# A change to a kernel

A Trainium2 kernel in raw Bass for eight cores. Each change is traced through the code before it is run; then its result is given, and at the end why.

## The inputs

From the reference program:

~~~python
kernel_name = 'mk_adaln_d1_jaxref_1024_7e81a6'
def setup_inputs(seed: int = 0):
    np.random.seed(seed)
    _w = jnp.asarray
    def _L0_attn_setup():
        import jax, jax.numpy as jnp
        import numpy as np
        K_HEADS = 16
        key = jax.random.key(seed)
        k1, k2 = jax.random.split(key)
        z = jax.random.normal(k1, (2, 2048, 1024), dtype=jnp.float32)
        W_qkv = jax.random.normal(k2, (3072, 1024), dtype=jnp.float32) * (1.0 / np.sqrt(1024))
        return {'z': z, 'W_qkv': W_qkv}
    _L0_attn_in = _L0_attn_setup()
    def _L0_ffn_setup():
        import jax, jax.numpy as jnp
        import numpy as np
        HIDDEN = 1024
        INNER = 4096
        def _weight_quant(w):
            scale = 1.0 / jnp.clip(jnp.mean(jnp.abs(w)), 1e-05)
            wq = jnp.clip(jnp.round(w * scale), -1.0, 1.0) / scale
            return w + jax.lax.stop_gradient(wq - w)
        def _act_quant(x):
            scale = 127.0 / jnp.clip(jnp.max(jnp.abs(x), axis=-1, keepdims=True), 1e-05)
            xq = jnp.clip(jnp.round(x * scale), -128.0, 127.0) / scale
            return x + jax.lax.stop_gradient(xq - x)
        def _bitlinear(x, w):
            return jnp.einsum('bsi,oi->bso', _act_quant(x), _weight_quant(w))
        key = jax.random.key(seed)
        k0, k1, k2, k3 = jax.random.split(key, 4)
        x = jax.random.normal(k0, (4, 2048, HIDDEN), dtype=jnp.float32)
        w_gate = jax.random.normal(k1, (INNER, HIDDEN), dtype=jnp.float32) / np.sqrt(HIDDEN)
        w_up = jax.random.normal(k2, (INNER, HIDDEN), dtype=jnp.float32) / np.sqrt(HIDDEN)
        w_down = jax.random.normal(k3, (HIDDEN, INNER), dtype=jnp.float32) / np.sqrt(INNER)
        return {'x': x, 'w_gate': w_gate, 'w_up': w_up, 'w_down': w_down}
    _L0_ffn_in = _L0_ffn_setup()
    _L0_c = _w((lambda *s: np.random.randn(*s).astype(np.float32) * 0.05)(8, 1024))
    _L0_wmod = _w((lambda *s: np.random.randn(*s).astype(np.float32) * 0.05)(1024, 6 * 1024) * (1024 ** -0.5))
    _d = {
        "L0_attn_z": _L0_attn_in["z"],
        "L0_attn_W_qkv": _L0_attn_in["W_qkv"],
        "L0_ffn_w_gate": _L0_ffn_in["w_gate"],
        "L0_ffn_w_up": _L0_ffn_in["w_up"],
        "L0_ffn_w_down": _L0_ffn_in["w_down"],
        "L0_c": _L0_c,
        "L0_wmod": _L0_wmod,
    }
    _x0 = _d["L0_attn_z"]
    _d["L0_attn_z"] = jax.random.normal(jax.random.fold_in(jax.random.key(seed), 1), (8, 2048, 1024), dtype=_x0.dtype)
    del _x0
    return _d
~~~

## The kernel

This version passes the check below. Parts that the changes do not touch are left out, as marked.

~~~python
import numpy as np
import concourse.bass as bass
import concourse.mybir as mybir
from collections import defaultdict, deque, namedtuple
from concourse.bass_utils import run_bass_kernel_spmd
F32 = mybir.dt.float32
BF16 = mybir.dt.bfloat16
I32 = mybir.dt.int32
FP8 = mybir.dt.float8e4
AF = mybir.ActivationFunctionType
ALU = mybir.AluOpType
AX = mybir.AxisListType.X
D, T, NH, DH, NI = 1024, 2048, 16, 64, 4096
NP = NH // 2
NDB = D // 128
RND = 1.5 * 2.0 ** 23
EPS = 1e-5
ROOT = float(127 << 22)
INV_ROOT = float(0x5f3759df)
TOP = 320.0
BANK_GAP = 4
SUM_GAP = 3
NPT = 6
LAST = 32 * 16
NV = 4
# ... lines 26 to 33 stand in the diff
    def __init__(self):
        self.slots = []
        self.jobs = []
        self.jid = {}
        self.nth = {}
        self.proj = defaultdict(list)
        self.av = defaultdict(list)
        self.div = defaultdict(list)
        self.add = defaultdict(list)
        self.x2 = defaultdict(list)
# ... lines 44 to 47 left out
        self.use = {}
        self.sqi = {}
        self.uses = [0] * 4
        self.piece = {}
# ... lines 52 to 55 left out
    def make_sets(self):
        self.sets = {}
        last, n = [None] * 3, 0
# ... lines 59 to 63 left out
        for kind, g in phases:
            for i in range(16 if kind == "A" else 2):
                self.sets[(kind, g, i)] = (n % 3, last[n % 3])
                last[n % 3] = (kind, g, i)
                n += 1
    def bank(self, b):
        self.uses[b] += 1
        return b, self.uses[b]
    def job(self, kind, a, b, c, n, cost, bank):
        j = len(self.jobs)
        self.jobs.append(Job(kind, a, b, c, n, cost, *self.bank(bank)))
        self.jid[(kind, a, b, c)] = j
        if kind == "qk":
            self.sqi[(a, b, c)] = len(self.sqi)
        return j
# ... lines 79 to 94 stand in the diff
        free_at = [0.0, 0.0]
        scaled = set()
        def put(kind, a, b, c, first=False):
            n, cost = size[kind]
            (queue.appendleft if first else queue.append)((kind, a, b, c, n, cost))
            st["due"] += n * cost
            if kind == "qk":
                st["due"] += 1.0
        def free_bank(force):
            busy = None if st["cur"] is None else self.jobs[st["cur"]].bank
# ... lines 105 to 113 left out
        def one(slot, force):
# ... lines 115 to 129 left out
            J = self.jobs[j]
# ... lines 131 to 191 left out
        def tick(slot, step, lead, gap):
            for _ in range(len(later)):
                when, what = later.popleft()
# ... lines 195 to 224 left out
        side, qside, ready, x2 = deque(), deque(), set(), set()
# ... lines 226 to 263 left out
        while avs:
# ... lines 265 to 273 left out
            while avs and avs[0] // 16 * 16 + AV_FIRST + AV_STEP * (avs[0] % 16) <= s and avs[0] <= s - 2:
                a = avs.popleft()
                self.av[slot].append(a)
                if a % 16 == 15:
# ... lines 278 to 282 left out
                    self.add[at].append(g)
                    at = ("s", s + 5) if g < 31 else ("end",)
                    self.x2[at].append(("store", g))
                    if g + 2 < 32:
                        self.x2[("s", s + 8)].append(("load", g + 2))
            if s < LAST:
                run(slot, min(max(st["due"] / max(1, 15 - kt), 1.0), 2.0))
            if s >= 29 * 16 and 28 in x2 and not queue and not sums and st["cur"] is None:
                if not began:
                    began = True
                    st["one"] = True
                    norm2(0)
                if side:
# ... lines 296 to 303 stand in the diff
        while side:
            ln_stages(("end",))
        hooks = [0]
        def hook_a(slot, rate):
# ... lines 308 to 355 left out
    def wait_ge(self, sem, count):
        if self.seen.get(sem.name, 0) < count:
            self.eng.wait_ge(sem, count)
            self.seen[sem.name] = count
def build_nc():
    nc = bass.Bass("TRN2", target_bir_lowering=False)
    plan = Plan()
    def din(name, shape, dt=F32):
        return nc.dram_tensor(name, shape, dt, kind="ExternalInput").ap()
# ... lines 365 to 377 left out
    x2_d = nc.dram_tensor("x2d", [T, D], F32, kind="Internal").ap()
    row_d = nc.dram_tensor("rowd", [4, D], F32, kind="Internal").ap()
# ... lines 380 to 389 left out
    cst = at("cst_s", 1.5, [128, 4], F32)
    modv = at("modv", 1.53125, [128, 48], F32)
    avec = at("avec", 1.71875, [128, 8], F32)
    bvec = at("bvec", 1.75, [128, 8], F32)
    gav = at("gav", 1.78125, [128, 8], F32)
    gbv = at("gbv", 1.8125, [128, 8], F32)
# ... lines 396 to 401 left out
    rstd = at("rstd", 2.6875, [128, 48], F32)
    macc = at("macc", 206, [128, 96], F32)
    mstat = at("mstat", 2.34375, [128, 12], F32)
    nkm = at("nkm", 2.40625, [128, 16], F32)
# ... lines 406 to 411 left out
    xin = [at("xin%d" % i, (o, o, 145, 173)[i // 4] + 16 * (i // 4 == 1) + 4 * (i % 4),
# ... lines 413 to 418 left out
    hA = at("hA", o, [128, NDB * T], BF16)
    o = 99
    Vt = [at("Vt%d" % i, o + 4.5 * i, [128, 32 * VP], BF16) for i in range(NV)]
    gaB = at("gaB", o + 18, [128, 1024], F32)
    Kz = [[at("Kz%d%d" % (i, h), o + 24 + 8 * i + 4 * h, [128, T], BF16) for h in range(2)]
          for i in range(2)]
    Qz = [[at("Qz%d%d" % (i, h), o + 40 + 2 * i + h, [128, 512], BF16) for h in range(2)]
# ... lines 426 to 438 left out
    yrt = at("yrt", o + 4, [128, 512], F32)
# ... lines 440 to 469 left out
    def bankS(i):
        return psS[:, i * 512:(i + 1) * 512]
# ... lines 472 to 485 left out
    sem = nc.alloc_semaphore
    d_const, d_const2, d_c = sem("d_const"), sem("d_const2"), sem("d_c")
    d_x = [sem("d_x%d" % i) for i in range(16)]
    d_wm = [sem("d_wm%d" % i) for i in range(16)]
    d_wqk = [sem("d_wqk%d" % i) for i in range(2)]
    d_wv = sem("d_wv")
    d_stg = [sem("d_stg%d" % i) for i in range(NSTG)]
    d_td = [sem("d_td%d" % i) for i in range(2)]
    d_xr = [sem("d_xr%d" % i) for i in range(2)]
    d_x2 = [sem("d_x2_%d" % i) for i in range(2)]
    d_x2n = sem("d_x2n")
    d_row = [sem("d_row%d" % i) for i in range(4)]
    d_rowl = [sem("d_rowl%d" % i) for i in range(4)]
    d_dt = [sem("d_dt%d" % i) for i in range(4)]
    d_xo = [sem("d_xo%d" % i) for i in range(4)]
    d_out = [sem("d_out%d" % i) for i in range(4)]
    pe_turn, pe_proj, pe_score, pe_av = sem("pe_turn"), sem("pe_proj"), sem("pe_score"), sem("pe_av")
# ... lines 503 to 512 stand in the diff
    km_done, div_done, x2_done = sem("km_done"), sem("div_done"), sem("x2_done")
    sum_done, scale_done = sem("sum_done"), sem("scale_done")
    ln_r, ln_max, ln_rnd, dg_done = sem("ln_r"), sem("ln_max"), sem("ln_rnd"), sem("dg_done")
    v_ty, v_gup, v_mab, v_comb, v_dg2, v_vq, v_ot = (
        sem("v_ty"), sem("v_gup"), sem("v_mab"), sem("v_comb"), sem("v_dg2"), sem("v_vq"), sem("v_ot"))
    own_g = sem("own_g")
    fills, x_normp, q_done, p1_done, xo_done = (
        sem("fills"), sem("x_normp"), sem("q_done"), sem("p1_done"), sem("xo_done"))
    aff, siz = sem("aff"), sem("siz")
    stg_free = [sem("stg_free%d" % i) for i in range(NSTG)]
    jobs, jid, nth = plan.jobs, plan.jid, plan.nth
    def k_ready(c, n):
        J = jobs[jid[("qk", c, 1, n)]]
        return out[J.bank], J.use
    def v_ready(c, u):
        J = jobs[jid[("v", c // 2, u, 0)]]
        return out[J.bank], J.use
    def wm_slot(k):
        return k if k < 16 else k % 6
    def wm_count(k):
        return 16 * sum(wm_slot(i) == wm_slot(k) for i in range(k + 1))
    def wm_before(k):
        return max([i + 1 for i in range(k) if wm_slot(i) == wm_slot(k)], default=0)
# ... lines 536 to 554 stand in the diff
                                       xin[t][:, db * 128:(db + 1) * 128], ident)
                ins.then_inc(pe_turn, 1)
        def take(b, use):
            if use > 1:
                pe.wait_ge(out[b], use - 1)
        def proj(j, i0, i1):
            J = jobs[j]
            bank = bankP(J.bank)
            if J.kind == "qk":
                c, w, n = J.a, J.b, J.c
                if i0 == 0:
                    pe.wait_ge(d_wqk[c % 2], 16 * (c // 2 + 1))
                    take(J.bank, J.use)
                wt = wqk[c % 2]
                for i in range(i0, i1):
                    ins = te.matmul(bank, wt[:, (w * 8 + i) * 128:(w * 8 + i + 1) * 128],
                                    hA[:, i * T + n * 512:i * T + (n + 1) * 512],
                                    start=(i == 0), stop=(i == 7))
            elif J.kind == "nm":
                sq = plan.sqi[(J.a, J.b, J.c)]
                pe.wait_ge(act_sq, sq + 1)
                take(J.bank, J.use)
                ins = te.matmul(bank, bswap, sqn[sq % 2], start=True, stop=True)
            elif J.kind == "v":
                p, u = J.a, J.b
                if i0 == 0:
                    pe.wait_ge(d_wv, 16 * (p + 1))
                    take(J.bank, J.use)
                for i in range(i0, i1):
                    k, db = i // 8, i % 8
                    kt = 2 * u + k
                    ins = te.matmul(bank[:, k * 256:(k + 1) * 256],
                                    hA[:, db * T + kt * 128:db * T + (kt + 1) * 128],
                                    wv[:, db * 256:(db + 1) * 256],
                                    start=(db == 0), stop=(db == 7))
            else:
                pe.wait_ge(sum_done, J.a + 1)
                take(J.bank, J.use)
                ins = te.matmul(bank[:, 0:1], onesf, mstat[:, 4 * J.a + 2:4 * J.a + 3],
                                start=True, stop=True)
            if i1 == J.n:
                ins.then_inc(pe_proj, 1)
        def scores(s):
            g, kt = s // 16, s % 16
            c, q = g // 4, g % 4
            b = s % 2
            if s >= 2:
# ... lines 602 to 607 stand in the diff
            ins.then_inc(pe_score, 1)
        def weigh(a):
            g, kt = a // 16, a % 16
            c = g // 4
            if kt == 0:
# ... lines 613 to 618 left out
            for hd in range(2):
                vo = (kt * 2 + hd) * VP
                for t in range(4):
                    ins = te.matmul((psA, psD)[hd][:, t * 65:(t + 1) * 65],
# ... lines 623 to 625 left out
            ins.then_inc(pe_av, 1)
        def norm2(g, stage):
            if stage[:4] == "turn":
# ... lines 629 to 631 left out
                for k in range(8):
                    ins = te.transpose(psT[:, k * 128:(k + 1) * 128],
                                       hb[:, k * 128:(k + 1) * 128], identb)
                ins.then_inc(pe_lnT, 1)
            elif stage == "spread":
                take(*plan.use[("spread", g)])
                pe.wait_ge(dg_done, g + 1)
                for k in range(2):
                    ins = te.matmul(bankP(0)[:, k * 128:(k + 1) * 128], onesf,
                                    dg1[:, k * 128:(k + 1) * 128], start=True, stop=True)
                ins.then_inc(pe_lnS, 1)
        def quant(g, stage):
            if stage == "maxT":
                take(*plan.use[("qmaxT", g)])
                pe.wait_ge(v_comb, g + 1)
                for k in range(2):
                    ins = te.transpose(bankP(1)[:, k * 128:(k + 1) * 128],
                                       mab1[:, k * 128:(k + 1) * 128], ident)
                ins.then_inc(pe_qT, 1)
            elif stage == "spread":
                take(*plan.use[("qspread", g)])
                pe.wait_ge(v_dg2, g + 1)
                for k in range(2):
                    ins = te.matmul(bankP(1)[:, k * 128:(k + 1) * 128], onesf,
# ... lines 656 to 664 left out
        def emptied(kind, g, i, second):
            b, last = plan.sets[(kind, g, i)]
# ... lines 667 to 675 left out
        def gate_up(g):
            pe.wait_ge(out[0], plan.use[("turn1", g)][1])
            for i in range(16):
                gate, up = pair_of("A", g, i)
                if g == 0:
                    for m in range(2):
                        sb, use = plan.piece[("tern", m, 2 * i + 1)]
                        pe.wait_ge(stg_free[sb], use)
                emptied("A", g, i, 0)
                for o_ in range(2):
                    for db in range(8):
                        w = ((2 * i + o_) * 8 + db) * 128
                        ins = te.matmul(gate[:, o_ * 256:(o_ + 1) * 256], tg[:, w:w + 128],
                                        hq[g % 2][:, db * 256:(db + 1) * 256],
                                        start=(db == 0), stop=(db == 7))
                ins.then_inc(pe_gate, 1)
                emptied("A", g, i, 1)
                for o_ in range(2):
                    for db in range(8):
                        w = ((2 * i + o_) * 8 + db) * 128
                        ins = te.matmul(up[:, o_ * 256:(o_ + 1) * 256], tu[:, w:w + 128],
                                        hq[g % 2][:, db * 256:(db + 1) * 256],
                                        start=(db == 0), stop=(db == 7))
                ins.then_inc(pe_up, 1)
                between(("A", g, i))
        def down(g):
            gqb = gq[g % 2]
            for dh in range(2):
                for ch in range(4):
                    d = 8 * g + 4 * dh + ch
                    for tt in range(2):
                        bank = pair_of("C", g, dh)[tt]
# ... lines 708 to 710 left out
                        for o_ in range(8):
# ... lines 712 to 715 left out
                            ins = te.matmul(bank, gqb[:, at_:at_ + 128],
                                            dt8[d % 4][:, o_ * 512:(o_ + 1) * 512],
                                            start=(oc == 0), stop=(oc == 31))
                        ins.then_inc(pe_down, 1)
                        if g < 7:
# ... lines 721 to 742 stand in the diff
            if s < LAST:
                for piece in plan.proj[("g", s)]:
                    proj(*piece)
                scores(s)
            for a in plan.av[slot]:
                weigh(a)
            for piece in plan.proj[slot]:
                proj(*piece)
# ... lines 751 to 767 left out
    def scalar_program():
        act, se = View(nc.scalar), nc.scalar
        def spread_out(x):
            var4 = bass.AP(bnm.tensor, 1, [[8, 128], [2, 4]])
# ... lines 772 to 784 stand in the diff
                sq = plan.sqi[(J.a, J.b, J.c)]
                act.wait_ge(pe_proj, nth[j])
                if sq >= 2:
                    before = [k for k, i in plan.sqi.items() if i == sq - 2][0]
                    act.wait_ge(pe_proj, nth[jid[("nm",) + before]])
                se.activation(sqn[sq % 2], bankP(J.bank), AF.Square).then_inc(act_sq, 1)
        def squared(slot):
            for j, i0, i1 in plan.proj[slot]:
                if i1 == jobs[j].n:
                    squares(j)
# ... lines 795 to 802 left out
        def quant(g, stage):
            if stage[0] == "q":
                i = int(stage[1:])
                act.wait_ge(v_vq, 16 * g + i + 1)
                se.activation(vq[i % 2], vq[i % 2], AF.Identity, bias=cst[:, 1:2]).then_inc(act_off, 1)
                act.wait_ge(act_off, 16 * g + i + 1)
                se.activation(gq[g % 2][:, i * 1024:i * 1024 + 512], vq[i % 2], AF.Identity,
                              bias=cst[:, 2:3]).then_inc(act_gq, 1)
        def between(slot):
# ... lines 812 to 815 left out
            for kind, m, k in plan.parts[slot]:
                if kind == "p2" and (slot[0] != "s" or slot[1] >= LAST):
                    b, use = plan.piece[("tern", m, k)]
# ... lines 819 to 824 left out
        def gate_up(g):
            def size_of(i):
                act.wait_ge(v_gup, 16 * g + i + 1)
                se.activation(sg[i % 3], gup[g % 2][:, i * 512:(i + 1) * 512],
                              AF.Abs).then_inc(act_abs, 1)
            for i in range(16):
                act.wait_ge(v_ty, 16 * g + i + 1)
                se.activation(sg[i % 3], sg[i % 3], AF.Silu).then_inc(act_silu, 1)
# ... lines 833 to 835 left out
            size_of(15)
        se.dma_start(out=cst, in_=cst_d).then_inc(d_const, 16)
        se.dma_start(out=ident, in_=identf_d).then_inc(d_const, 16)
        act.wait_ge(d_const, 32)
# ... lines 840 to 860 stand in the diff
                squared(("g", s))
                act.wait_ge(pe_score, s + 1)
                if s >= NPT:
                    act.wait_ge(pe_av, s - NPT + 1)
                se.activation(PT[s % NPT], psS[:, (s % 2) * 1024:(s % 2 + 1) * 1024], AF.Exp,
                              scale=0.125).then_inc(act_exp, 1)
            squared(slot)
# ... lines 868 to 882 left out
    def vector_program():
        dve, ve = View(nc.vector), nc.vector
        own = [0]
        def then(ins):
            ins.then_inc(own_v, 1)
            own[0] += 1
        def wait_own():
            dve.wait_ge(own_v, own[0])
        def mod_dot(k):
            dve.wait_ge(d_wm[wm_slot(k)], wm_count(k))
            dve.wait_ge(silu_c, 1)
            dve.wait_ge(mod_done, k)
            ve.scalar_tensor_tensor(mjunk, wm[wm_slot(k)], 1.0, cB, ALU.mult, ALU.mult,
                                    accum_out=modv[:, k:k + 1]).then_inc(mod_done, 1)
        def gate_vec(dst, col, done):
            src = modv[:, col:col + 8]
            tq, uq = gtmp[:, 0:8], gtmp[:, 8:16]
            dve.wait_ge(mod_done, col + 8)
            ve.tensor_scalar(tq, src, 0.25, None, ALU.max)
            ve.tensor_scalar(uq, src, -0.25, None, ALU.min)
            then(ve.tensor_scalar(dst, src, 0.0, None, ALU.is_ge))
            wait_own()
            then(ve.tensor_sub(tq, tq, uq))
            wait_own()
# ... lines 907 to 914 stand in the diff
                then(ve.bn_stats(bns[:, i * 12 + 6:i * 12 + 12], xs[:, 512:1024]))
                wait_own()
# ... lines 917 to 923 stand in the diff
            dve.wait_ge(x_sd, n + 1)
            then(ve.reciprocal(r[:, 4:8], r[:, 0:4]))
# ... lines 926 to 931 stand in the diff
            for _ in range(3):
                wait_own()
                then(ve.tensor_mul(t, y, y))
                wait_own()
                then(ve.scalar_tensor_tensor(t, t, -0.5, v, ALU.mult, ALU.mult))
                wait_own()
                then(ve.scalar_tensor_tensor(y, t, 1.5, y, ALU.add, ALU.mult))
        def take_out(j):
            J = jobs[j]
            bank = bankP(J.bank)
            if J.kind == "qk":
# ... lines 943 to 946 left out
                else:
                    dst = [Qz[(4 * c + n) % 3][h][half(h), :] for h in range(2)]
# ... lines 949 to 951 left out
                    dve.wait_ge(pe_score, behind + 1)
                dve.wait_ge(fills, 8)
                ve.tensor_copy(dst[0], bank[half(0), :])
                ve.tensor_copy(dst[1], bank[half(1), :]).then_inc(out[J.bank], 1)
            elif J.kind == "nm":
                c, w, n = J.a, J.b, J.c
                dve.wait_ge(pe_proj, nth[j])
                dve.wait_ge(q_done, sum(jobs[i].kind == "nm" and not jobs[i].b for i in range(j)))
                if w:
                    ve.reduce_max(nkm[:, n:n + 1], bank, axis=AX).then_inc(out[J.bank], 1)
                    if n == 3:
                        dve.wait_ge(out[J.bank], J.use)
                        then(ve.reduce_max(nkm[:, 4:5], nkm[:, 0:4], axis=AX))
                        wait_own()
                        then(ve.tensor_scalar(nkm[:, 5:6].bitcast(I32), nkm[:, 4:5].bitcast(I32),
                                              0.5, ROOT, ALU.mult, ALU.add))
                        wait_own()
                        ve.tensor_scalar(nkm[:, 6 + c % 2:7 + c % 2], nkm[:, 5:6], -1.0, None,
                                         ALU.mult).then_inc(km_done, 1)
                else:
                    ve.tensor_scalar(yrt.bitcast(I32), bank.bitcast(I32), 0.5, ROOT,
                                     ALU.mult, ALU.add).then_inc(out[J.bank], 1)
            elif J.kind == "v":
                p, u = J.a, J.b
                dve.wait_ge(pe_proj, nth[j])
                dve.wait_ge(fills, 8)
                for i in range(2):
# ... lines 979 to 983 left out
                    src = bank.rearrange("p (k j h e) -> p k j h e", k=2, j=2, h=2)[:, :, i, :, :]
                    if p:
                        dve.wait_ge(d_rowl[0], 16)
                        gate = gaB[:, c * 128:(c + 1) * 128].rearrange("p (h e) -> p h e", h=2)
                        ins = ve.tensor_tensor(dst, src, gate.unsqueeze(1).broadcast_to(
                            [128, 2, 2, 64]), ALU.mult)
                    else:
                        ins = ve.tensor_copy(dst, src)
                ins.then_inc(out[J.bank], 1)
            else:
                ms = mstat[:, 4 * J.a:4 * J.a + 4]
                dve.wait_ge(pe_proj, nth[j])
# ... lines 996 to 999 left out
        def taken_out(slot):
            for j, i0, i1 in plan.proj[slot]:
                if i1 == jobs[j].n:
                    take_out(j)
# ... lines 1004 to 1012 left out
        def norm2(g, stage):
            t = int(stage[-1]) if stage[-1].isdigit() else 0
            x = x2n[:, t * 1024:(t + 1) * 1024]
            bank = bankP(0)
# ... lines 1017 to 1051 left out
            elif stage == "alpha":
# ... lines 1053 to 1058 left out
                for k in range(2):
                    ins = ve.tensor_scalar(dg1[:, k * 128:(k + 1) * 128], ident, sc1[:, 2 + k:3 + k],
# ... lines 1061 to 1108 left out
        def background(slot):
            for kind, m, k in plan.parts[slot]:
                if kind == "mean":
                    b, use = plan.piece[("mean", m, k)]
# ... lines 1113 to 1115 left out
                elif kind == "sum":
                    b, use = plan.piece[("mean", m, 31)]
# ... lines 1118 to 1126 left out
                elif kind == "p2" and slot[0] == "s" and slot[1] < LAST:
                    b, use = plan.piece[("tern", m, k)]
# ... lines 1129 to 1142 left out
        def gate_up(g):
# ... lines 1144 to 1162 left out
            for i in range(16):
                dve.wait_ge(pe_gate, 16 * g + i + 1)
                dve.wait_ge(out[0], plan.use[("spread", g)][1])
                dve.wait_ge(v_mab, 16 * g + (i - 2 if i > 2 else 0))
                ve.tensor_tensor(
                    sg[i % 3].rearrange("p (o t) -> p o t", o=2),
                    pair_of("A", g, i)[0].rearrange("p (o t) -> p o t", o=2), bc3(alB[g % 2], 2),
                    ALU.mult).then_inc(v_ty, 1)
# ... lines 1171 to 1178 left out
        def down(g):
            for dh in range(2):
                for i in range(8):
                    if i >= 6:
# ... lines 1183 to 1185 left out
                        dve.wait_ge(own_v, gm_at[g])
                        dve.wait_ge(d_rowl[3], 16)
                        if n >= 2:
                            dve.wait_ge(xo_done, n - 1)
                        ve.scalar_tensor_tensor(
                            ot[n % 2], pair_of("C", g, dh)[tt],
                            sc2[:, 4 + 2 * (g % 2) + tt:5 + 2 * (g % 2) + tt],
# ... lines 1193 to 1217 stand in the diff
            mod_dot(k)
        gate_vec(gav, 16, gav_done)
        for slot in steps:
            s = slot[1]
            if s < LAST:
                taken_out(("g", s))
            for g in plan.div[slot]:
                divide(g)
            taken_out(slot)
# ... lines 1227 to 1244 left out
    def gpsimd_program():
        pool, ge = View(nc.gpsimd), nc.gpsimd
        rows = {"tern": 0, "own": 0, "q": 0, "x2": 0}
        def load_wqk(c):
            if c >= 2:
                pool.wait_ge(pe_proj, nth[jid[("qk", c - 2, 0, 3)]])
            ge.dma_start(out=wqk[c % 2], in_=wqk_d[c * 128:(c + 1) * 128, :]).then_inc(d_wqk[c % 2], 16)
        def load_wv(p):
            if p:
                pool.wait_ge(pe_proj, nth[jid[("v", p - 1, 7, 0)]])
            ge.dma_start(out=wv, in_=wv_d[p * 128:(p + 1) * 128, :]).then_inc(d_wv, 16)
        def shift_rows(slot):
            for j, i0, i1 in plan.proj[slot]:
                J = jobs[j]
                if J.kind == "nm" and not J.b and i1 == J.n:
                    c, n = J.a, J.c
                    col = nkm[:, 6 + c % 2:7 + c % 2]
                    qz = Qz[(4 * c + n) % 3]
                    pool.wait_ge(out[J.bank], J.use)
                    pool.wait_ge(km_done, c + 1)
# ... lines 1265 to 1272 stand in the diff
                                     ALU.mult, ALU.add).then_inc(q_done, 1)
                    rows["q"] += 1
        def add_residual(g):
            b = g % 2
            c = g // 4
            pool.wait_ge(div_done, g + 1)
            pool.wait_ge(d_rowl[0], 16)
            pool.wait_ge(q_done, rows["q"])
            if c < 2:
                r3 = Rt.rearrange("p (t e) -> p t e", t=4)
                ge.tensor_tensor(r3, r3, bc4(gaB[:, c * 128:(c + 1) * 128]),
                                 ALU.mult).then_inc(own_g, 1)
                rows["own"] += 1
                pool.wait_ge(own_g, rows["own"])
            pool.wait_ge(d_xr[b], 16 * (g // 2 + 1))
            ge.tensor_tensor(xr[b], xr[b], Rt, ALU.add).then_inc(x2_done, 1)
            rows["x2"] += 1
        def norm2(g, stage):
            t = int(stage[-1]) if stage[-1].isdigit() else 0
            x = x2n[:, t * 1024:(t + 1) * 1024]
            if stage[:4] == "unit":
                pool.wait_ge(ln_r, g + 1)
                pool.wait_ge(q_done, rows["q"])
                ge.tensor_scalar(x, x, lnr[:, t:t + 1], lnr[:, 2 + t:3 + t], ALU.mult,
                                 ALU.add).then_inc(own_g, 1)
                rows["own"] += 1
            elif stage[:3] == "mul":
                pool.wait_ge(own_g, rows["own"])
                pool.wait_ge(d_rowl[1], 16)
                ge.tensor_tensor(x, x, bB, ALU.mult).then_inc(own_g, 1)
                rows["own"] += 1
                mul_at[t] = rows["own"]
            elif stage[:3] == "add":
                pool.wait_ge(own_g, mul_at[t])
# ... lines 1307 to 1312 left out
        def background(slot):
            for kind, m, k in plan.parts[slot]:
                if kind == "p1":
                    b, use = plan.piece[("tern", m, k)]
                    pool.wait_ge(d_stg[b], 16 * use)
                    pool.wait_ge(scale_done, m + 1)
                    pool.wait_ge(q_done, rows["q"])
                    ge.tensor_scalar(stg[b], stg[b], mstat[:, 4 * m + 1:4 * m + 2], RND,
                                     ALU.mult, ALU.add).then_inc(own_g, 1)
                    rows["own"] += 1
                    pool.wait_ge(own_g, rows["own"])
# ... lines 1324 to 1331 left out
        def add_out(n):
            pool.wait_ge(v_ot, n + 1)
            pool.wait_ge(d_xo[n % 4], 16 * (n // 4 + 1))
            ge.tensor_tensor(xo[n % 4], xo[n % 4], ot[n % 2], ALU.add).then_inc(xo_done, 1)
        for i in range(NV):
            ge.memset(Vt[i], 1.0)
        for i in range(3):
            for h in range(2):
                ge.memset(Qz[i][h], 0.0)
        for i in range(2):
            for h in range(2):
                ge.memset(Kz[i][h], 0.0).then_inc(fills, 1)
                pool.wait_ge(fills, 4 * i + 2 * h + 1)
# ... lines 1345 to 1363 stand in the diff
                c, q = s // 64, s // 16 % 4
                shift_rows(("g", s))
                if q == 3 and c + 2 < NP:
                    load_wqk(c + 2)
# ... lines 1368 to 1373 stand in the diff
                norm2(g, stage)
            background(slot)
        for g in plan.add[("end",)]:
            add_residual(g)
# ... lines 1378 to 1396 left out
    def sync_program():
        sp, sy = View(nc.sync), nc.sync
        def x_load(t):
            sy.dma_start(out=xin[t], in_=x_d[t * 128:(t + 1) * 128, :]).then_inc(d_x[t], 16)
        def mod_load(k):
            b = wm_slot(k)
            sp.wait_ge(mod_done, wm_before(k))
            sy.dma_start(out=wm[b], in_=wmod_d[k * 128:(k + 1) * 128, :]).then_inc(d_wm[b], 16)
# ... lines 1405 to 1418 stand in the diff
            b = g % 2
            c, q = g // 4, g % 4
            sp.wait_ge(d_x2[b], 16 * (g // 2))
            sy.dma_start(out=xr[b].rearrange("p (t e) -> p t e", t=4),
                         in_=block(x_d, c, q)).then_inc(d_xr[b], 16)
        def store_x2(g):
            b = g % 2
            c, q = g // 4, g % 4
            sp.wait_ge(x2_done, g + 1)
            sy.dma_start(out=block(x2_d, c, q),
# ... lines 1429 to 1435 stand in the diff
                sp.wait_ge(pe_proj, nth[jid[("qk", 7, 0, 3)]])
                if g == 0:
                    load_row(1)
                sp.wait_ge(d_x2[last % 2], 16 * (last // 2 + 1))
                if g:
                    sp.wait_ge(ln_rnd, 2 * g)
                src = bass.AP(x2_d.tensor, g * 256 * D, [[D, 128], [128 * D, 2], [1, D]])
                sy.dma_start(out=x2n.rearrange("p (t e) -> p t e", t=2), in_=src).then_inc(d_x2n, 16)
                if g == 0:
                    load_row(2)
                    load_row(3)
        def background(slot):
            for kind, m, k in plan.parts[slot]:
                if kind == "p2" and m == 2:
                    b, use = plan.piece[("tern", m, k)]
                    sp.wait_ge(stg_free[b], use)
                    sy.dma_start(out=td_d[:, k * 1024:(k + 1) * 1024],
                                 in_=tdo[k % 2]).then_inc(d_td[k % 2], 16)
            for kind, m, k in plan.loads[slot]:
                if kind == "mod":
                    mod_load(k)
                else:
                    b, use = plan.piece[(kind, m, k)]
                    sp.wait_ge(pe_turn, 32)
                    if b == 4:
                        sp.wait_ge(mod_done, 16)
                    if use > 1:
                        sp.wait_ge(stg_free[b], use - 1)
                    src = (wg_d, wu_d, wd_d)[m]
                    sy.dma_start(out=stg[b], in_=src[:, k * 1024:(k + 1) * 1024]).then_inc(d_stg[b], 16)
# ... lines 1466 to 1469 left out
        def down_loads(n):
# ... lines 1471 to 1485 left out
            sp.wait_ge(d_out[b], 16 * (n // 4))
            if n == 3:
                for i in range(2):
                    sp.wait_ge(d_td[i], 16 * 16)
# ... lines 1490 to 1493 left out
        def store(n):
            sp.wait_ge(xo_done, n + 1)
            sy.dma_start(out=out_block(out_d, n), in_=xo[n % 4]).then_inc(d_out[n % 4], 16)
        def down(g):
            for dp in range(4):
                if dp < 3:
                    down_loads(4 * g + dp + 1)
                if dp == 2:
                    store(4 * g)
                    store(4 * g + 1)
# ... lines 1504 to 1507 left out
            store(4 * g + 2)
            store(4 * g + 3)
        sy.dma_start(out=cB, in_=bass.AP(c_d.tensor, 0, [[0, 128], [1, D]])).then_inc(d_c, 16)
        for t in range(4):
            x_load(t)
        for k in range(16):
            mod_load(k)
        for t in range(4, 8):
# ... lines 1516 to 1522 stand in the diff
            mod_load(k)
        load_xr(0)
        load_xr(1)
        for k in range(22, 24):
# ... lines 1527 to 1546 left out
        for b in range(4):
            sp.wait_ge(d_out[b], 16 * 8)
# ... lines 1549 to 1556 left out
def kernel(L0_attn_z, L0_attn_W_qkv, L0_ffn_w_gate, L0_ffn_w_up, L0_ffn_w_down,
# ... lines 1558 to 1578 left out
    shared = {
# ... lines 1580 to 1583 left out
        "cst": np.tile(np.array([[EPS, RND, -RND, 0.0]], f32), (128, 1)),
# ... lines 1585 to 1597 left out
~~~

## The check

Each version is built for the chip and then run in the instruction-level simulator with its race detector on. The run must end, and the outputs must be finite and agree with the reference within bounds. A version can fail by a data race, a semaphore race, a deadlock, NaN or inf, wrong values, a read of memory that it has not written, or a refusal by the build. The simulator fills memory that was never written with NaN and refuses most reads of bytes that still belong to an earlier tile.

## Change 1, to the kernel above

~~~diff
--- before.py
+++ after.py
@@ -26,8 +26,7 @@
 NSTG = 6
 DVE_RATE, POOL_RATE, LEAD, GAP = 0.62, 0.75, 8, 5
 VP = 72
-ON_POOL = (1, 2, 3)
-ON_ACT = (range(8), range(8), range(8), (1, 3, 4, 5, 7))
+ON_ACT = ((0, 2, 3, 5, 6), (0, 1, 3, 4, 6, 7), range(8), (0, 2, 4, 6))
 AV_FIRST, AV_STEP = 4.0, 0.9
 Job = namedtuple("Job", "kind a b c n cost bank use")
 class Plan:
@@ -79,16 +78,16 @@
     def finished(self, j):
         self.nth[j] = len(self.nth) + 1
     def make(self):
-        order = [("qk", 0, 1, 0), ("v", 0, 0, 0), ("v", 0, 1, 0),
-                 ("qk", 0, 1, 1), ("nm", 0, 1, 0), ("v", 0, 2, 0), ("v", 0, 3, 0),
-                 ("qk", 0, 1, 2), ("nm", 0, 1, 1), ("v", 0, 4, 0), ("v", 0, 5, 0),
-                 ("qk", 0, 1, 3), ("nm", 0, 1, 2), ("v", 0, 6, 0), ("nm", 0, 1, 3),
-                 ("qk", 0, 0, 0), ("v", 0, 7, 0), ("nm", 0, 0, 0)]
+        order = [(0, "qk", 0, 1, 0), (0, "qk", 0, 0, 0), (0, "v", 0, 0, 0), (0, "v", 0, 1, 0),
+                 (1, "qk", 0, 1, 1), (1, "nm", 0, 1, 0), (1, "nm", 0, 0, 0),
+                 (2, "v", 0, 2, 0), (2, "v", 0, 3, 0),
+                 (3, "qk", 0, 1, 2), (3, "nm", 0, 1, 1), (3, "v", 0, 4, 0), (3, "v", 0, 5, 0),
+                 (4, "qk", 0, 1, 3), (4, "nm", 0, 1, 2), (4, "v", 0, 6, 0), (4, "nm", 0, 1, 3),
+                 (4, "v", 0, 7, 0)]
         size = {"qk": (8, 1.0), "nm": (1, 1.0), "v": (16, 0.5), "sc": (1, 0.5)}
-        for j, o in enumerate(order):
+        for j, (phase, *o) in enumerate(order):
             self.job(*o, *size[o[0]], j % 4)
-            self.proj[("P", (0, 0, 0, 1, 1, 1, 1, 2, 2, 2, 2, 3, 3, 3, 3, 3, 3, 3)[j])].append(
-                (j, 0, self.jobs[j].n))
+            self.proj[("P", phase)].append((j, 0, self.jobs[j].n))
             self.finished(j)
         queue, sums = deque(), deque()
         st = {"cur": None, "at": 0, "due": 0.0, "one": False, "now": 0}
@@ -296,8 +295,6 @@
                     ln_stages(slot)
             tick(slot, s, LEAD, GAP)
             step += 1
-        self.x2[("s", 5)].append(("row", 0))
-        self.x2[("s", 8)].append(("rowload", 0))
         for table in (self.x2, self.add):
             for slot in [k for k in table if k[0] == "s" and k[1] >= step]:
                 table[("end",)][:0] = table.pop(slot)
@@ -503,10 +500,10 @@
     pe_lnT, pe_lnS = sem("pe_lnT"), sem("pe_lnS")
     pe_gate, pe_up, pe_down = sem("pe_gate"), sem("pe_up"), sem("pe_down")
     pe_qT, pe_qS = sem("pe_qT"), sem("pe_qS")
-    silu_c, x_sd, x_norm0, act_turn = sem("silu_c"), sem("x_sd"), sem("x_norm0"), sem("act_turn")
+    silu_c, x_sd, x_norma, act_turn = sem("silu_c"), sem("x_sd"), sem("x_norma"), sem("act_turn")
     act_sq, act_exp = sem("act_sq"), sem("act_exp")
     act_silu, act_abs, act_off, act_gq = sem("act_silu"), sem("act_abs"), sem("act_off"), sem("act_gq")
-    own_v = sem("own_v")
+    own_v, x_normv, row_v = sem("own_v"), sem("x_normv"), sem("row_v")
     x_var, x_stat, turn_v, avec_done = sem("x_var"), sem("x_stat"), sem("turn_v"), sem("avec_done")
     mod_done, gav_done, gbv_done, vb_done = sem("mod_done"), sem("gav_done"), sem("gbv_done"), sem("vb_done")
     out = [sem("out%d" % i) for i in range(4)]
@@ -536,19 +533,19 @@
     steps = plan.slots
     def tensor_program():
         pe, te = View(nc.tensor), nc.tensor
+        def turned(n, last):
+            pe.wait_ge(act_turn, sum(len(ON_ACT[i]) for i in range(n)) +
+                       sum(i in ON_ACT[n] for i in range(last + 1)))
+            pe.wait_ge(turn_v, sum(8 - len(ON_ACT[i]) for i in range(n)) +
+                       sum(i not in ON_ACT[n] for i in range(last + 1)))
         def turn(n):
-            if n == 0:
-                pe.wait_ge(x_norm0, 4)
-            else:
-                pe.wait_ge(x_normp, 4 * n)
+            pe.wait_ge(x_norma, (4, 6, 8, 8)[n])
+            pe.wait_ge(x_normp, (0, 2, 4, 6)[n])
+            pe.wait_ge(x_normv, (0, 0, 0, 2)[n])
             for db in range(8):
                 b = db % 4
                 if 8 * n + db >= 4:
-                    p = 8 * n + db - 4
-                    if p // 8 < 3 or p % 8 in ON_ACT[3]:
-                        pe.wait_ge(act_turn, min(p, 24) + sum(i < p % 8 for i in ON_ACT[3]) * (p >= 24) + 1)
-                    else:
-                        pe.wait_ge(turn_v, sum(i not in ON_ACT[3] for i in range(p % 8)) + 1)
+                    turned((8 * n + db - 4) // 8, (db - 4) % 8)
                 for i in range(4):
                     t = n * 4 + i
                     ins = te.transpose(bankS(b)[:, i * 128:(i + 1) * 128],
@@ -602,6 +599,7 @@
                 pe.wait_ge(act_exp, s - 1)
             pe.wait_ge(*k_ready(c, kt // 4))
             pe.wait_ge(q_done, 4 * c + q + 1)
+            pe.wait_ge(row_v, 1)
             for hd in range(2):
                 ins = te.matmul(bankS(2 * b + hd), Kz[c % 2][hd][:, kt * 128:(kt + 1) * 128],
                                 Qz[g % 3][hd], start=True, stop=True)
@@ -721,22 +719,22 @@
                             between(("C", g, 8 * dh + 2 * ch + tt))
         pe.wait_ge(d_const, 32)
         turn(0)
-        pe.wait_ge(act_turn, 8)
+        turned(0, 7)
         for piece in plan.proj[("P", 0)]:
             proj(*piece)
         turn(1)
+        turned(1, 7)
+        pe.wait_ge(d_const2, 48)
+        for phase in (1, 2):
+            for piece in plan.proj[("P", phase)]:
+                proj(*piece)
         turn(2)
-        pe.wait_ge(act_turn, 16)
-        pe.wait_ge(d_const2, 48)
-        for piece in plan.proj[("P", 1)]:
+        turned(2, 7)
+        for piece in plan.proj[("P", 3)]:
             proj(*piece)
         turn(3)
-        pe.wait_ge(act_turn, 24)
-        for piece in plan.proj[("P", 2)]:
-            proj(*piece)
-        pe.wait_ge(act_turn, 29)
-        pe.wait_ge(turn_v, 3)
-        for piece in plan.proj[("P", 3)]:
+        turned(3, 7)
+        for piece in plan.proj[("P", 4)]:
             proj(*piece)
         for slot in steps:
             s = slot[1]
@@ -772,13 +770,19 @@
             act.wait_ge(x_var, x + 1)
             se.activation(rstd[:, 12 * x:12 * x + 4], var4, AF.Sqrt,
                           bias=cst[:, 0:1]).then_inc(x_sd, 1)
-        def turned(n):
-            for db in ON_ACT[n]:
+        def turned(n, dbs):
+            for db in dbs:
                 act.wait_ge(pe_turn, 8 * n + db + 1)
                 act.wait_ge(avec_done, 1)
                 se.activation(hA[:, db * T + n * 512:db * T + (n + 1) * 512], bankS(db % 4),
                               AF.Identity, scale=avec[:, db:db + 1],
                               bias=modv[:, db:db + 1]).then_inc(act_turn, 1)
+        def normalise(n, tiles):
+            act.wait_ge(x_stat, n + 1)
+            for i in tiles:
+                xs = xin[4 * n + i]
+                se.activation(xs, xs, AF.Identity, scale=rstd[:, 12 * n + 4 + i:12 * n + 5 + i],
+                              bias=rstd[:, 12 * n + 8 + i:12 * n + 9 + i]).then_inc(x_norma, 1)
         def squares(j):
             J = jobs[j]
             if J.kind == "qk":
@@ -840,21 +844,22 @@
         act.wait_ge(d_c, 16)
         se.activation(cB, cB, AF.Silu).then_inc(silu_c, 1)
         spread_out(0)
-        act.wait_ge(x_stat, 1)
-        for i in range(4):
-            se.activation(xin[i], xin[i], AF.Identity, scale=rstd[:, 4 + i:5 + i],
-                          bias=rstd[:, 8 + i:9 + i]).then_inc(x_norm0, 1)
-        turned(0)
+        normalise(0, range(4))
+        turned(0, ON_ACT[0])
         spread_out(1)
+        normalise(1, (0, 1))
+        squared(("P", 0))
+        turned(1, ON_ACT[1])
         spread_out(2)
-        squared(("P", 0))
-        turned(1)
+        normalise(2, (0, 1))
+        squared(("P", 1))
+        turned(2, range(4))
         spread_out(3)
-        turned(2)
-        squared(("P", 1))
-        turned(3)
-        squared(("P", 2))
+        turned(2, range(4, 8))
+        turned(3, ON_ACT[3])
+        se.activation(nkm[:, 14:15], cst[:, 3:4], AF.Exp)
         squared(("P", 3))
+        squared(("P", 4))
         for slot in steps:
             s = slot[1]
             if s < LAST:
@@ -907,8 +912,8 @@
             then(ve.tensor_mul(dst, dst, tq))
             wait_own()
             ve.tensor_add(dst, dst, uq).then_inc(done, 1)
-        def stats(n):
-            for i in range(4):
+        def stats(n, tiles):
+            for i in tiles:
                 xs = xin[n * 4 + i]
                 dve.wait_ge(d_x[n * 4 + i], 16)
                 ve.bn_stats(bns[:, i * 12:i * 12 + 6], xs[:, 0:512])
@@ -917,7 +922,9 @@
                 if n and i == 0:
                     dve.wait_ge(x_sd, n)
                 ins = ve.bn_aggr(bnm[:, 2 * i:2 * i + 2], bns[:, i * 12:i * 12 + 12])
-            ins.then_inc(x_var, 1)
+                if i == 3:
+                    ins.then_inc(x_var, 1)
+        def deviation(n):
             mu4 = bass.AP(bnm.tensor, 0, [[8, 128], [2, 4]])
             r = rstd[:, 12 * n:12 * n + 12]
             dve.wait_ge(x_var, n + 1)
@@ -926,6 +933,14 @@
             wait_own()
             ve.scalar_tensor_tensor(r[:, 8:12], mu4, -1.0, r[:, 4:8], ALU.mult,
                                     ALU.mult).then_inc(x_stat, 1)
+        def turned(n):
+            for db in range(8):
+                if db not in ON_ACT[n]:
+                    dve.wait_ge(pe_turn, 8 * n + db + 1)
+                    dve.wait_ge(avec_done, 1)
+                    ve.tensor_scalar(hA[:, db * T + n * 512:db * T + (n + 1) * 512],
+                                     bankS(db % 4), avec[:, db:db + 1], modv[:, db:db + 1],
+                                     ALU.mult, ALU.add).then_inc(turn_v, 1)
         def root_newton(y, v, t):
             then(ve.tensor_scalar(y.bitcast(I32), v.bitcast(I32), -0.5, INV_ROOT,
                                   ALU.mult, ALU.add))
@@ -1193,25 +1208,36 @@
                             gbB[:, dh * 512:(dh + 1) * 512], ALU.mult, ALU.mult).then_inc(v_ot, 1)
                     if g < 7:
                         between(("C", g, 8 * dh + i))
-        stats(0)
+        stats(0, range(4))
+        deviation(0)
         for k in range(16):
             mod_dot(k)
         dve.wait_ge(mod_done, 16)
         ve.tensor_scalar(avec, modv[:, 8:16], 1.0, None, ALU.add).then_inc(avec_done, 1)
-        stats(1)
-        stats(2)
+        turned(0)
+        stats(1, range(4))
+        deviation(1)
         taken_out(("P", 0))
-        stats(3)
+        stats(2, (0, 1))
+        turned(1)
+        stats(2, (2, 3))
+        deviation(2)
         taken_out(("P", 1))
-        for db in range(8):
-            if db not in ON_ACT[3]:
-                dve.wait_ge(pe_turn, 24 + db + 1)
-                dve.wait_ge(avec_done, 1)
-                ve.tensor_scalar(hA[:, db * T + 1536:db * T + 2048], bankS(db % 4),
-                                 avec[:, db:db + 1], modv[:, db:db + 1], ALU.mult,
-                                 ALU.add).then_inc(turn_v, 1)
+        stats(3, range(4))
+        deviation(3)
+        for i in (2, 3):
+            xs = xin[12 + i]
+            dve.wait_ge(x_stat, 4)
+            ve.tensor_scalar(xs, xs, rstd[:, 40 + i:41 + i], rstd[:, 44 + i:45 + i], ALU.mult,
+                             ALU.add).then_inc(x_normv, 1)
         taken_out(("P", 2))
+        turned(3)
         taken_out(("P", 3))
+        taken_out(("P", 4))
+        dve.wait_ge(out[jobs[jid[("nm", 0, 0, 0)]].bank], jobs[jid[("nm", 0, 0, 0)]].use)
+        dve.wait_ge(km_done, 1)
+        ve.tensor_scalar(Qz[0][1][0:1, :], yrt[0:1, :], nkm[0:1, 6:7], TOP, ALU.mult,
+                         ALU.add).then_inc(row_v, 1)
         dve.wait_ge(d_const, 32)
         dve.wait_ge(d_const2, 48)
         for k in range(16, 24):
@@ -1265,8 +1291,13 @@
                     pool.wait_ge(p1_done, rows["tern"])
                     pool.wait_ge(x2_done, rows["x2"])
                     pool.wait_ge(q_done, rows["q"])
-                    ge.tensor_scalar(qz[0][64:65, :], yrt[64:65, :], col[64:65, :], TOP,
-                                     ALU.mult, ALU.add).then_inc(own_g, 1)
+                    ins = ge.tensor_scalar(qz[0][64:65, :], yrt[64:65, :], col[64:65, :], TOP,
+                                           ALU.mult, ALU.add)
+                    if c == 0 and n == 0:
+                        ins.then_inc(q_done, 1)
+                        rows["q"] += 1
+                        continue
+                    ins.then_inc(own_g, 1)
                     rows["own"] += 1
                     pool.wait_ge(own_g, rows["own"])
                     ge.tensor_scalar(qz[1][0:1, :], yrt[0:1, :], col[0:1, :], TOP,
@@ -1345,19 +1376,20 @@
                 row = 64 * (1 - h)
                 ge.memset(Kz[i][h][row:row + 1, :], 1.0).then_inc(fills, 1)
                 pool.wait_ge(fills, 4 * i + 2 * h + 2)
-        pool.wait_ge(d_wm[9], 16)
+        pool.wait_ge(d_wm[12], 16)
         load_wqk(0)
+        pool.wait_ge(d_wm[15], 16)
         load_wv(0)
-        for n in range(1, 4):
-            if n == 1:
-                load_wqk(1)
+        for n, tiles in ((1, (2, 3)), (2, (2, 3)), (3, (0, 1))):
             pool.wait_ge(x_stat, n + 1)
-            for i in range(4):
+            for i in tiles:
                 xs = xin[n * 4 + i]
                 ge.tensor_scalar(xs, xs, rstd[:, 12 * n + 4 + i:12 * n + 5 + i],
                                  rstd[:, 12 * n + 8 + i:12 * n + 9 + i], ALU.mult,
                                  ALU.add).then_inc(x_normp, 1)
-        shift_rows(("P", 3))
+            if n == 2:
+                load_wqk(1)
+        shift_rows(("P", 1))
         for slot in steps:
             s = slot[1]
             if s < LAST and s % 16 == 0:
@@ -1368,6 +1400,14 @@
                 if q == 0 and c % 2 == 0 and c + 2 < NP:
                     load_wv((c + 2) // 2)
             shift_rows(slot)
+            if s == 11:
+                pool.wait_ge(gav_done, 1)
+                ge.dma_start(out=bass.AP(row_d.tensor, 0, [[8, 128], [1, 8]]),
+                             in_=gav).then_inc(d_row[0], 16)
+            elif s == 13:
+                pool.wait_ge(d_row[0], 16)
+                ge.dma_start(out=gaB, in_=bass.AP(row_d.tensor, 0, [[0, 128], [1, D]])).then_inc(
+                    d_rowl[0], 16)
             for g in plan.add[slot]:
                 add_residual(g)
             for g, stage in plan.ln[slot]:
@@ -1405,14 +1445,13 @@
         def block(dram, c, q):
             return bass.AP(dram.tensor, q * 512 * D + c * 128, [[D, 128], [128 * D, 4], [1, 128]])
         def store_row(k):
-            sp.wait_ge(*((gav_done, 1), (vb_done, 1), (mod_done, 32), (gbv_done, 1))[k])
-            src = (gav, bvec, modv[:, 24:32], gbv)[k]
+            sp.wait_ge(*((vb_done, 1), (mod_done, 32), (gbv_done, 1))[k - 1])
+            src = (bvec, modv[:, 24:32], gbv)[k - 1]
             sy.dma_start(out=bass.AP(row_d.tensor, k * D, [[8, 128], [1, 8]]),
                          in_=src).then_inc(d_row[k], 16)
         def load_row(k):
             sp.wait_ge(d_row[k], 16)
-            if k:
-                sp.wait_ge(pe_proj, nth[jid[("qk", 7, 0, 3)]])
+            sp.wait_ge(pe_proj, nth[jid[("qk", 7, 0, 3)]])
             sy.dma_start(out=rowB[k], in_=bass.AP(row_d.tensor, k * D, [[0, 128], [1, D]])).then_inc(
                 d_rowl[k], 16)
         def load_xr(g):
@@ -1429,7 +1468,7 @@
                          in_=xr[b].rearrange("p (t e) -> p t e", t=4)).then_inc(d_x2[b], 16)
         def residual(slot):
             for what, g in plan.x2[slot]:
-                {"store": store_x2, "load": load_xr, "row": store_row, "rowload": load_row}[what](g)
+                {"store": store_x2, "load": load_xr, "row": store_row}[what](g)
         def norm2(g, stage):
             if stage == "load":
                 last = 28 + g // 2
@@ -1516,7 +1555,7 @@
             x_load(t)
         for dst, src in ((identb, identb_d), (bswap, bswap_d), (onesf, onesf_d)):
             sy.dma_start(out=dst, in_=src).then_inc(d_const2, 16)
-        sp.wait_ge(d_wm[12], 16)
+        sp.wait_ge(d_wm[6], 16)
         for t in range(8, 16):
             x_load(t)
         for k in range(16, 22):
~~~

### Trace

1. The hunks, in the diff's order.
   - `ON_POOL` is dropped and `ON_ACT` is now four lists of 5, 6, 8 and 4 entries.
   - `order` gains a phase field. `("nm",0,0,0)` moves from index 17 to index 6, `("qk",0,0,0)` from 15 to 1, and banks stay `j % 4`.
   - The `row` and `rowload` entries for row 0 leave `plan.x2`.
   - Semaphores: `x_norm0` becomes `x_norma`; `x_normv` and `row_v` are new.
   - Tensor: `turned(n, last)`, new waits in `turn`, `row_v` in `scores`, five phases.
   - Scalar: `normalise`, split `turned`, a dummy Exp into `nkm[:, 14:15]`.
   - Vector: `stats`/`deviation` split, `turned`, two `xin` tiles normalised, a row of `Qz[0][1]` written.
   - Pool: for `c == 0 and n == 0` only row 64 is written, then `q_done`; the load waits change; tiles (2,3), (2,3), (0,1); `shift_rows(("P", 1))`; row 0 is stored and loaded at s = 11 and 13.
   - Sync: rows 1 to 3 only, and `d_wm[6]` in place of `d_wm[12]`.

2. Normalisation counts. Scalar handles 4, 2, 2 and 0 tiles, so the totals are 4, 6, 8, 8. Pool handles 0, 2, 2, 2, totals 0, 2, 4, 6. Vector handles 2 for n = 3. These match the three tuples in `turn`. Vector reads `rstd[:, 40+i]`, which equals 12·3+4+i. Every tile is covered once.

3. Turn counts. Vector takes db 1, 4, 7 for n = 0, db 2, 5 for n = 1, none for n = 2, and db 1, 3, 5, 7 for n = 3. For n = 1, db = 0 the tensor side calls `turned(0, 4)`, giving `act_turn >= 3` (db 0, 2, 3) and `turn_v >= 2` (db 1, 4). Bank 0 last held n = 0, db 4, which is vector's second. The reuse is closed. `turned(3, 7)` asks for 23 and 9, the full totals.

4. Jobs and banks by hand: 0 qk K0 (b0), 1 qk Q0 (b1), 2 v0 (b2), 3 v1 (b3), 4 qk K1 (b0), 5 nm K0 (b1), 6 nm Q0 (b2), 7 v2 (b3), 8 v3 (b0), 9 qk K2 (b1), 10 nm K1 (b2), 11 v4 (b3), 12 v5 (b0), 13 qk K3 (b1), 14 nm K2 (b2), 15 v6 (b3), 16 nm K3 (b0), 17 v7 (b1). `sqi` gives K0 0, Q0 1, K1 2, K2 3, K3 4. The nm of K0 needs `act_sq >= 1`, which comes from `squared(("P", 0))`. The nm of K1 needs 3, from `squared(("P", 1))`. The square of K1 waits for job 5, which tensor issues in phase 1 without needing that square. No cycle arises there.

5. Does moving the Q0 norm ahead of three of the K norms meet any count taken over job order? `take_out` for every nm job, K or Q, runs
   `dve.wait_ge(q_done, sum(jobs[i].kind == "nm" and not jobs[i].b for i in range(j)))`
   before `if w:`. The field `b` is `w`, so the term counts Q norms with a smaller index. Job 5: range(5) holds none, so 0. Job 6: range(6) holds none, so 0. Job 10 (nm K1): range(10) holds job 6, so 1. Jobs 14 and 16 also get 1. In the old order the Q norm was job 17, so all four K norms waited for 0.

6. Who raises `q_done` to 1? The printed increments are both in Pool's `shift_rows`. The first to run is in `shift_rows(("P", 1))`, for job 6. Ahead of it stand `pool.wait_ge(out[J.bank], J.use)` and `pool.wait_ge(km_done, c + 1)`, that is `km_done >= 1`. `scores` waits for `q_done >= 4 * c + q + 1`, which fits exactly one increment per query group, so an earlier hidden increment would not fit the scheme.

7. Who raises `km_done`? Vector's `take_out` of nm K with `n == 3`, job 16, in `taken_out(("P", 4))`. On vector that comes after `taken_out(("P", 3))`, which contains job 10. The chain is: vector at job 10 waits for `q_done >= 1`; Pool waits for `km_done >= 1`; `km_done` comes from vector at job 16, behind job 10. The cycle closes on itself. `View.wait_ge` drops a wait only when `seen` already holds the count; `q_done` starts at 0 in vector's view, so the wait is emitted. An engine's queue is FIFO and its wait blocks what follows, so job 16 cannot overtake.

8. Is something else met earlier? Tensor up to phase 3: job 9 needs `out[1] >= 2` (jobs 1 and 5), job 10 needs `out[2] >= 2` (jobs 2 and 6), job 12 needs `out[0] >= 3` (jobs 0, 4, 8). Vector supplies these in P 0 to P 2. Vector's `turned(3)` needs `pe_turn >= 26`, and tensor reaches `turn(3)` after phase 3 without job 10 being taken out. So vector does arrive at job 10. Tensor then passes job 13 (`out[1] >= 3`, job 9 taken) and stops at job 14, which needs `out[2] >= 3`, the take-out of job 10. Scalar stops later, in its main loop, since `scores` never starts.

9. The new row write. Vector reads `yrt[0:1]` and writes `Qz[0][1][0:1, :]` after `out` and `km_done`, while Pool writes row 64 of `Qz[0][0]`. The tiles differ, and `scores` waits for both `q_done` and `row_v`. Vector's next write of `yrt` waits for `q_done >= 1`, which covers Pool's read of it. Both memset fills precede, because `take_out` of Q0 waits for `fills >= 8`. The exchange is sound but never reached.

10. Row 0 now goes through Pool: store after `gav_done`, load after `d_row[0]`, with readers waiting on `d_rowl[0]`. Whether bytes of `gaB` overlap another buffer still in use at s = 13 depends on left-out lines; `o + 18` is exactly the end of the four 4.5-KiB Vt tiles, and `gaB` ends at `o + 22`, before `Kz`. Nothing overlaps among the printed ones.

11. Weighing. The counts for turns, normalisation and banks hold. The one fault is the `q_done` count in `take_out`, taken over job index and now including a norm whose shift waits for the later `km_done`. It depends on no timing: vector, Pool and tensor all stop in the prologue on every schedule. The forecast is a deadlock.

Verdict before the run: it deadlocks (chance of passing: 3 in 100).

### Result

The version deadlocked.

~~~text
DeadlockException: Deadlock detected!
simulate(): machine quiescent with 5 timeline(s) still parked — deadlock:
  Core 0: DVE waits for PL, PL waits for DVE.
  Core 0: DVE is stuck at I-16226 (EventSemaphore, just before kernel.py:976): q_done (Sem226) is 0 and must be >= 1. PL I-19525 (TensorScalarPtr, kernel.py:1294) would add 1, but comes 1 instruction after I-19524, where PL is stuck; 31 more instructions would add to it.
  Core 0: PL is stuck at I-19524 (EventSemaphore, just before kernel.py:1294): km_done (Sem207) is 0 and must be >= 1. DVE I-16249 (TensorScalarPtr, kernel.py:984) would add 1, but comes 23 instructions after I-16226, where DVE is stuck; 7 more instructions would add to it.
  Core 0: ACT is stuck at I-13318 (EventSemaphore, just before kernel.py:870): pe_score (Sem173) is 0 and must be >= 1. PE I-533 (Matmult, kernel.py:604) would add 1, but comes 42 instructions after I-491, where PE is stuck; 511 more instructions would add to it.
  Core 0: PE is stuck at I-491 (EventSemaphore, just before kernel.py:574): out2 (Sem205) is 2 and must be >= 3. DVE I-16227 (TensorReduce, kernel.py:976) would add 1, but comes 1 instruction after I-16226, where DVE is stuck; 1 more instruction would add to it.
  Core 0: SP is stuck at I-20528 (EventSemaphore, just before kernel.py:1444): mod_done (Sem199) is 16 and must be >= 17. DVE I-16259 (TensorScalarPtr, kernel.py:900) would add 1, but comes 33 instructions after I-16226, where DVE is stuck; 31 more instructions would add to it.
~~~

## Trying a fix

Step 7 found this cycle: DVE waits for `q_done` 1, PL for `km_done` 1; ACT, PE and SP are parked behind it. A key norm must wait only for shifts of earlier pairs, which read the reused `nkm` column; hence its count in `take_out` is mended, keeping the new order.

~~~diff
--- before.py
+++ after.py
@@ -972,5 +972,6 @@
                 c, w, n = J.a, J.b, J.c
                 dve.wait_ge(pe_proj, nth[j])
-                dve.wait_ge(q_done, sum(jobs[i].kind == "nm" and not jobs[i].b for i in range(j)))
+                dve.wait_ge(q_done, sum(jobs[i].kind == "nm" and not jobs[i].b and
+                                        (not w or jobs[i].a < c) for i in range(j)))
                 if w:
                     ve.reduce_max(nkm[:, n:n + 1], bank, axis=AX).then_inc(out[J.bank], 1)
~~~

Jobs 10, 14 and 16 now wait for no shift, so job 16 raises `km_done` and Pool can raise `q_done`. Query norms keep their full count, which protects `yrt`; key norms of later pairs still wait for all earlier pairs' shifts queued before them. The main risk is a fault beyond the prologue, in the split row writes or the moved `gaB` load, which the deadlock hid. The printed waits order both, so a pass is likely. Chance of passing: 82 in 100.

The patched version passed the check.

The run confirms that the cycle is gone and that no second fault lay behind it in the simulator; the patched version was not run on a chip. The patch cures the fault and keeps the new order. "A key norm must wait only for shifts of earlier pairs" asks too much: column `6 + c % 2` needs the shifts of pair `c - 2`. "The printed waits order both" rests partly on left-out lines for `gaB`.

## Why change 1 failed

An unmet wait holds the later instructions of its engine, so a wait may not ask for an increment that itself needs a later job of that engine.

The same wait stands in the passing kernel. There the only Q norm of the prologue had index 17, after all four K norms, so each of them waited for 0. A chip would hang too, since neither semaphore can rise (not run).

The trace in hindsight. The forecast was right, and steps 5 to 7 decided it. The counts 0, 0, 1, 1, 1 for indices 5, 6, 10, 14 and 16 recount correctly. Step 8's stop of tensor at job 14 matches the message.

Step 6 inferred that no hidden `q_done` increment exists. The message lists one plus 31 more, which is 32 groups, and settles it.

Step 10 rests partly on left-out buffer lines. The deadlocked run reached neither its loads nor the row exchange of step 9. The patched version changes only the wait, and it passed with both in place.

To carry over. When a job list is reordered, recompute every wait whose count is taken over job index. For each one, check that the increment it asks for does not itself wait for a later job on the same engine.
